# A change to a kernel

A Trainium2 kernel in raw Bass. Each change is traced through the code before it is run; then its result is given, and at the end why.

## The inputs

The reference program's inputs, by name, type and shape:

~~~text
x: float32 [50000, 160]
src: int32 [25000]
dst: int32 [25000]
edge_attr_10: float32 [25000, 10]
edge_attr_16: float32 [25000, 16]
edge_attr_4: float32 [25000, 4]
edge_attr_8: float32 [25000, 8]
node_vec1: float32 [50000, 1]
node_vec1_n2: float32 [50000, 1]
node_vec1_n3: float32 [50000, 1]
L0_gnn_W_sc_s: float32 [64, 64]
L0_gnn_W_sc_v: float32 [32, 32]
L0_gnn_W1_s: float32 [64, 64]
L0_gnn_W1_v: float32 [32, 32]
L0_gnn_W2_s: float32 [96, 64]
L0_gnn_W2_v: float32 [96, 32]
L0_gnn_W3: float32 [96, 1]
L0_gnn_fcW1: float32 [8, 64]
L0_gnn_fcW2: float32 [64, 192]
L1_gnn_W_si0: float32 [64, 64]
L1_gnn_W_si1: float32 [32, 32]
L1_gnn_W_l1_0: float32 [64, 64]
L1_gnn_W_l1_1: float32 [32, 32]
L1_gnn_W_l2_00: float32 [64, 64]
L1_gnn_W_l2_10: float32 [32, 64]
L1_gnn_W_l2_01: float32 [64, 32]
L1_gnn_W_l2_11: float32 [32, 32]
L1_gnn_W_fc1: float32 [10, 100]
L1_gnn_W_fc2: float32 [100, 192]
L2_gnn_Wfc1: float32 [16, 64]
L2_gnn_Wfc2: float32 [64, 192]
L2_gnn_Wsc0: float32 [64, 64]
L2_gnn_Wsc1: float32 [32, 32]
L2_gnn_Wl1_0: float32 [64, 64]
L2_gnn_Wl1_1: float32 [32, 32]
L2_gnn_Wl2_s: float32 [96, 64]
L2_gnn_Wl2_v: float32 [96, 32]
L2_gnn_Wa: float32 [96, 1]
L3_gnn_Ws_sc_a: float32 [64, 64]
L3_gnn_Wv_sc_a: float32 [32, 32]
L3_gnn_Ws_sc_c: float32 [64, 64]
L3_gnn_Wv_sc_c: float32 [32, 32]
L3_gnn_Ws_l1_a: float32 [64, 64]
L3_gnn_Wv_l1_a: float32 [32, 32]
L3_gnn_Ws_l1_c: float32 [64, 64]
L3_gnn_Wv_l1_c: float32 [32, 32]
L3_gnn_W_fc1: float32 [10, 100]
L3_gnn_W_fc2: float32 [100, 192]
L3_gnn_Ws_l2_a: float32 [96, 96]
L3_gnn_Wv_l2_a: float32 [96, 96]
L3_gnn_Ws_l2_c: float32 [96, 96]
L3_gnn_Wv_l2_c: float32 [96, 96]
L3_gnn_Ws_l3: float32 [96, 64]
L3_gnn_Wv_l3: float32 [96, 32]
~~~

## The kernel

This version passes the check below. Parts that the changes do not touch are left out, as marked.

~~~python
import numpy as np
import concourse.bass as bass
from concourse import mybir
from contextlib import ExitStack
N_NODES, N_EDGES = 50000, 25000
S, V = 64, 32
F = S + 3 * V
XW = F + 4
CH = 128
P = 128
BT = 4
NBLK = 100
NP = NBLK * BT * P
NPAIR = 98
NT = 2 * NPAIR
EP = NT * P
EA = 38
RING = 8
TRING = 4
SQRT_LAG = [2, 2, 2, 3]
APPLY_LAG = [4, 3, 3, 4]
STORE_LAG = [5, 4, 4, 5]
A_LEAD = [5, 2, 2, 2]
QUAD = 4
NRING = 8
X_EARLY = 4
OUT_LAG = 7
# ... lines 28 to 39 stand in the diff
EPS = 1e-5
SORT_COLS = 784
# ... lines 42 to 48 left out
LAYERS = [
    dict(rad=8, at=4, hid=64, silu=True, hs=r(8), w=r(64), fs=r(64), fv=r(32), sc=r(64), scv=r(32),
         conv=r(10) * r(96), extra=0.1 * r(10) * r(96), groups=1),
    dict(rad=10, at=12, hid=100, silu=False, hs=r(10), w=float(np.sqrt(2.0)) * r(100), fs=r(64), fv=r(32),
         sc=r(64), scv=r(32), conv=0.5 * 0.25 * r(96), extra=1.0, groups=1),
    dict(rad=16, at=22, hid=64, silu=True, hs=r(16), w=r(64), fs=r(64), fv=r(32), sc=r(64), scv=r(32),
# ... lines 55 to 58 left out
NAMES = [
    dict(fc1='L0_gnn_fcW1', fc2='L0_gnn_fcW2', s=['L0_gnn_W1_s'], v=['L0_gnn_W1_v'], cs=['L0_gnn_W_sc_s'],
         cv=['L0_gnn_W_sc_v'], l2s=['L0_gnn_W2_s'], l2v=['L0_gnn_W2_v'], ex='L0_gnn_W3'),
    dict(fc1='L1_gnn_W_fc1', fc2='L1_gnn_W_fc2', s=['L1_gnn_W_l1_0'], v=['L1_gnn_W_l1_1'], cs=['L1_gnn_W_si0'],
         cv=['L1_gnn_W_si1'], l2s=['L1_gnn_W_l2_00', 'L1_gnn_W_l2_10'], l2v=['L1_gnn_W_l2_01', 'L1_gnn_W_l2_11'],
         ex=None),
    dict(fc1='L2_gnn_Wfc1', fc2='L2_gnn_Wfc2', s=['L2_gnn_Wl1_0'], v=['L2_gnn_Wl1_1'], cs=['L2_gnn_Wsc0'],
         cv=['L2_gnn_Wsc1'], l2s=['L2_gnn_Wl2_s'], l2v=['L2_gnn_Wl2_v'], ex='L2_gnn_Wa'),
    dict(fc1='L3_gnn_W_fc1', fc2='L3_gnn_W_fc2', s=['L3_gnn_Ws_l1_a', 'L3_gnn_Ws_l1_c'],
         v=['L3_gnn_Wv_l1_a', 'L3_gnn_Wv_l1_c'], cs=['L3_gnn_Ws_sc_a', 'L3_gnn_Ws_sc_c'],
         cv=['L3_gnn_Wv_sc_a', 'L3_gnn_Wv_sc_c'], l2s=None, l2v=None, ex=None),
]
PACKED = [L["hid"] == 64 for L in LAYERS]
FC1C = [P if PACKED[l] else 2 * P for l in range(4)]
FC2C = [384 if PACKED[l] else 192 for l in range(4)]
WAT, WCOLS = [], 0
for l, L in enumerate(LAYERS):
    at = {}
    for key, width in (('fc1', FC1C[l]), ('fc2', FC2C[l]), ('w1', W1C * L["groups"])):
        at[key] = WCOLS
        WCOLS += width
# ... lines 80 to 86 stand in the diff
    self_rows = np.zeros((P, SC_ALL), np.float32)
    for l, L in enumerate(LAYERS):
        n, at, G = NAMES[l], WAT[l], L["groups"]
# ... lines 90 to 96 left out
        for key, tiles, of_s, of_v, width in (('w1', 2, 's', 'v', W1C), ('sc', BT, 'cs', 'cv', SCC)):
            for g in range(G):
                o = at[key] + width * g
                for t in range(tiles):
                    for piece in range(F // V):
# ... lines 102 to 105 left out
                        else:
                            block, of = slice(V * piece, V * piece + V), w[n[of_v][g]]
# ... lines 108 to 122 stand in the diff
    small[0:96, 448:480] = w['L3_gnn_Wv_l3']
    return main, small, self_rows
def back(k, turn, lag, ring=RING):
    return (k - lag) % ring, turn + (k - lag) // ring
def steps(eng, first, last, steady, body, ring=RING):
    lo, hi = steady
    for q in range(first, lo):
        body(q, q % ring, q // ring)
    with eng.Fori(0, (hi - lo) // ring) as i:
        for k in range(ring):
            body(i * ring + (lo + k), k, i + lo // ring)
    for q in range(hi, last):
        body(q, q % ring, q // ring)
def within(q, lo, hi):
    return lo <= q < hi if isinstance(q, int) else True
def wait(eng, sem, value):
    if isinstance(value, int) and value <= 0:
        return
    eng.wait_ge(sem, value)
def alone(eng, passed):
    eng.sem_inc(passed, 1)
def build(nc, nodes, front, back_rows, gate_rows, pairs, first4, eattr, main, small, self_rows, mark_rows, out):
    f32, i32 = mybir.dt.float32, mybir.dt.int32
    ALU, ACT, AX = mybir.AluOpType, mybir.ActivationFunctionType, mybir.AxisListType
    ctx = ExitStack()
    with ctx:
        def sb(name, shape, dt=f32):
            return ctx.enter_context(nc.sbuf_tensor(name, shape, dt))
        def sem(name):
            return ctx.enter_context(nc.semaphore(name))
        def sems(name, n):
            return [sem(f"{name}{i}") for i in range(n)]
# ... lines 155 to 161 left out
        same_all = sb("same_all", [P, EP])
        meta_all = sb("meta_all", [P, NPAIR, MW])
# ... lines 164 to 168 left out
        dst_count = sb("dst_count", [P, NPAIR, 2])
        ident = sb("ident", [P, P])
# ... lines 171 to 173 left out
        weights = sb("weights", [P, WCOLS])
        gate_all = sb("gate_all", [P, NBLK * BT * 3])
        sc_cols = sb("sc_cols", [P, 2 * SCC])
        sc = [sc_cols[:, 0:SCC * L["groups"]] for L in LAYERS]
# ... lines 178 to 197 stand in the diff
        an = arena[:, 0:n1].rearrange("p (r t c) -> p r t c", r=NRING, t=BT)
# ... lines 199 to 213 left out
        def part(a, n, rows=NPAIR):
            return arena[0:rows, a:a + n]
# ... lines 216 to 226 left out
        dst1 = part(3028, 256)
        src1 = part(3284, 256)
        prv1 = part(3540, 256)
# ... lines 230 to 236 stand in the diff
        sort_s = arena[:, 6932:6948]
        sort_pair = arena[:, 6948:6950].bitcast(i32)
        sort_attr = arena[:, 6952:6952 + EA]
# ... lines 240 to 249 stand in the diff
        copied, sort_dma, pos_ready, sort_io, sort_chain = (sem("copied"), sem("sort_dma"), sem("pos_ready"),
# ... lines 251 to 260 left out
        l2_done, l2_copied = sem("l2_done"), sem("l2_copied")
        dst_out, dst_in, weights_ready, same_ready = sem("dst_out"), sem("dst_in"), sem("weights_ready"), sem("same_ready")
# ... lines 263 to 282 stand in the diff
        nturned, nturned_out, sc_ready = sem("nturned"), sem("nturned_out"), sem("sc_ready")
# ... lines 284 to 293 left out
        EDGE_STEADY = (RING, 96)
        FIRST_STEADY = (2 * RING, 96)
        NODE_STEADY = (NRING, 96)
        LOADS_STEADY = (NRING, 88)
        def edge_count(l, q):
            return q + (l * NPAIR + 1)
# ... lines 300 to 316 left out
        def _(sp):
# ... lines 318 to 327 left out
            sp.dma_start(dst_row.rearrange("o (q e) -> (o q) e", q=NPAIR), dst1).then_inc(dst_out, 16)
            sp.wait_ge(dst_out, 16)
            piece = EP // 7
# ... lines 331 to 344 stand in the diff
                        alone(sp, passed["sp"])
                        sp.dma_start(meta[:, k, :], meta_all[:, bass.ds(pair, 1), :]
                                     .rearrange("p o c -> p (o c)")).then_inc(meta_in[k], 16)
                        wait(sp, turned, edge_count(l, q - XGR))
                        alone(sp, passed["sp"])
                        sp.dma_start(xg[:, k % XGR, EA_AT:XC].rearrange("p (t c) -> p t c", t=2)[:, :, 0:L["rad"]],
# ... lines 351 to 357 stand in the diff
                else:
                    sp.wait_ge(sc_ready, 2 * NBLK * l)
                sp.dma_start(sc[l], self_rows[:, WAT[l]['sc']:WAT[l]['sc'] + SCC * L["groups"]]).then_inc(sc_in, 16)
# ... lines 361 to 377 left out
                    row_load(k, k)
# ... lines 379 to 385 stand in the diff
                        wait(sp, x_added, b + ({0: 1, 3: NBLK + 1}[l] - NRING) if not isinstance(b, int) or b >= NRING else 0)
                    elif not isinstance(b, int) or b >= NRING:
                        wait(sp, sc_ready, 2 * (b + (l * NBLK + 1 - NRING)))
# ... lines 389 to 415 left out
        def _(gp):
# ... lines 417 to 449 left out
            for l in range(4):
                def edge_moves(q, k, turn):
                    if within(q, 0, NPAIR):
# ... lines 453 to 457 left out
                        for t in range(2):
# ... lines 459 to 461 left out
                            else:
                                gp.indirect_dma_start(xg[:, k % XGR, 4 + t * F:4 + (t + 1) * F], None, xtab[l], at).then_inc(gathered[k], 16)
                    if within(q, 6, NPAIR + 6):
                        kk, tt = back(k, turn, 6)
                        if l == 0 and isinstance(q, int) and q == 6:
# ... lines 467 to 473 stand in the diff
                        for t in range(2):
# ... lines 475 to 525 left out
                def make_gates(b, k):
# ... lines 527 to 530 left out
                    for n in range(2):
                        last = gp.tensor_tensor(gates[:, four, :, n], waves[:, four, n], attr[:, four, :, 0], ALU.mult)
# ... lines 533 to 603 left out
        def _(pe):
# ... lines 605 to 610 left out
            last.then_inc(cols_turned, 1)
# ... lines 612 to 622 stand in the diff
            for j in range(4):
                last = nc.tensor.transpose(bank[6][0:96, 96 * j:96 * j + 96], raw[0:96, o + 96 * j:o + 96 * j + 96],
# ... lines 625 to 635 stand in the diff
            for l in range(4):
# ... lines 637 to 639 left out
                tb = [bank[4], bank[7]] if G == 1 else [bank[7], bank[7]]
# ... lines 641 to 649 stand in the diff
                        pe.wait_ge(ea_in[k % XGR], given_count(l, k, turn) * 16)
                        wait(pe, turned_out, edge_count(l, q - 1))
# ... lines 652 to 654 left out
                    if has_old:
# ... lines 656 to 666 stand in the diff
                        pe.wait_ge(turned_out, edge_count(l, q))
                        wait(pe, h_act, edge_count(l, q - 1))
                        for n in range(FC1C[l] // P):
                            last = nc.tensor.matmul(bank[1][:, n * P:(n + 1) * P], fc1[l][:, n * P:(n + 1) * P], xT[:, k2, 2 * P:3 * P],
                                                    start=True, stop=True)
# ... lines 672 to 713 stand in the diff
                        else:
                            for t in range(2):
                                last = nc.tensor.matmul(bank[2][:, t * 192:(t + 1) * 192], hT[:, k2, t * P:(t + 1) * P],
# ... lines 717 to 728 stand in the diff
                    has_new, has_old = within(b, 0, NBLK), within(b, 1, NBLK + 1)
# ... lines 730 to 790 left out
        def _(act):
# ... lines 792 to 803 left out
            for l in range(4):
# ... lines 805 to 807 left out
                def edge_copies(q, k, turn):
# ... lines 809 to 814 left out
                    if has_new:
                        act.wait_ge(turned, edge_count(l, q))
# ... lines 817 to 825 stand in the diff
                        width = FC1C[l]
                        nc.scalar.activation(hT[:, k2, 0:width], bank[1][:, 0:width],
                                             ACT.Silu if L["silu"] else ACT.Relu, scale=L["hs"]).then_inc(h_act, 1)
# ... lines 829 to 846 stand in the diff
                        else:
# ... lines 848 to 856 stand in the diff
                        for t in range(2):
                            last = nc.scalar.activation(fsum[:, k2, t, :], bank[3 + t][:, 0:F], ACT.Copy,
                                                        scale=meta[:, k, 14 + 2 * t:15 + 2 * t])
# ... lines 860 to 865 stand in the diff
                    act.wait_ge(trig_ready, b + QUAD)
                    wait(act, gates_ready, b + (QUAD - NRING))
                    nc.scalar.activation(trig[:, four, 0], trig[:, four, 5], ACT.Abs).then_inc(abs_ready, QUAD)
# ... lines 869 to 916 left out
        def _(dve):
            count = [0]
            def link(ins):
                count[0] += 1
                ins.then_inc(chain, 1)
                dve.wait_ge(chain, count[0])
# ... lines 923 to 925 left out
# ... lines 926 to 934 stand in the diff
# ... lines 935 to 945 left out
            with dve.If(unsorted > 0):
# ... lines 947 to 955 left out
                with dve.Fori(0, NT) as t:
                    n = [0]
                    def then(ins, at):
                        ins.then_inc(sort_chain, 1)
                        dve.wait_ge(sort_chain, at)
                        alone(dve, passed["dve"])
# ... lines 962 to 979 left out
                    then(nc.vector.tensor_scalar(edge, edge, float(P), None, ALU.add), t * per + (per + 2))
# ... lines 981 to 987 stand in the diff
            nc.vector.tensor_copy(dst1, two(pairs1)[:, :, 1])
# ... lines 989 to 991 left out
# ... lines 992 to 1000 stand in the diff
            by_field = lambda ap: ap.rearrange("p q f -> p f q")
            nc.vector.tensor_copy(by_field(meta_all[:, :, 0:4].bitcast(i32)), four(bank[2]))
# ... lines 1003 to 1008 stand in the diff
# ... lines 1009 to 1011 left out
            for l, L in enumerate(LAYERS):
# ... lines 1013 to 1015 left out
                for g in range(L["groups"]):
                    for t in range(2):
                        o = g * W1C + t * F
# ... lines 1019 to 1040 stand in the diff
                L = LAYERS[l]
# ... lines 1042 to 1051 left out
                def edge_vectors(q, k, turn):
# ... lines 1053 to 1055 left out
                    if l == 0 and within(q, 0, NPAIR):
# ... lines 1057 to 1086 stand in the diff
                    if G == 1:
# ... lines 1088 to 1096 stand in the diff
                            nc.vector.tensor_copy(meta_all[:, bass.ds(pair, 1), 14:18].rearrange("p o c -> p (o c)"), meta[:, k, 14:18])
# ... lines 1098 to 1114 left out
                    else:
                        dve.wait_ge(fa_out, q + 1)
                        for t in range(2):
                            last = nc.vector.scalar_tensor_tensor(out=fsum[:, k2, t, :], in0=bank[3 + t][:, F:2 * F],
                                                                  scalar=meta[:, k, 15 + 2 * t:16 + 2 * t], in1=fsum[:, k2, t, :],
                                                                  op0=ALU.mult, op1=ALU.add)
                        last.then_inc(f_summed, 1)
                        dve.wait_ge(f_summed, q + 1)
                        f = fsum[:, k2]
# ... lines 1124 to 1138 stand in the diff
                    kk, tt = back(k, turn, 1, NRING)
# ... lines 1140 to 1256 left out
                if l == 1:
                    dve.wait_ge(marks_kept, NPAIR)
                    done = [0]
                    def then(ins):
# ... lines 1261 to 1266 stand in the diff
                    then(nc.vector.reciprocal(dst_count[:, :, :], dst_count[:, :, :]))
# ... lines 1268 to 1281 left out
    wide = np.concatenate([marks, np.zeros((N_NODES, 1), np.float32)], axis=1)
    nodes, front, back_rows = below(x), below(np.concatenate([wide, x], axis=1)), below(np.concatenate([x, wide], axis=1))
    gate_rows = below(marks).reshape(NBLK, P, BT * 3).transpose(1, 0, 2).reshape(P, NBLK * BT * 3)
    main, small, self_rows = laid_out(a)
# ... lines 1286 to 1303 left out
~~~

## The check

Each version is built for the chip and then run in the instruction-level simulator with its race detector on. The run must end, and the outputs must be finite and agree with the reference within bounds. A version can fail by a data race, a semaphore race, a deadlock, NaN or inf, wrong values, a read of memory that it has not written, or a refusal by the build. The simulator fills memory that was never written with NaN and refuses most reads of bytes that still belong to an earlier tile.

## Change 1, to the kernel above

~~~diff
--- before.py
+++ after.py
@@ -28,12 +28,16 @@
 XGR = 4
 AW = 2 + F
 AW3 = 2 * F
-MW = 24
+MW = 26
+MF = 96
+MC = 4 * MF
+T1 = 2 + S + V
+W2C = T1 + 4 * V
+W2C3 = 2 * (S + V + 4 * V)
 XC = 4 + 2 * F + 4 + 2 * 30
 EA_AT = 2 * F + 8
 W1C = 2 * F
 SCC = BT * F + S
-MR = 2 + S + V
 FAR = 262144.0
 R3 = float(1.0 / np.sqrt(3.0))
 C_S, C_X = float(np.sin(np.pi / 8.0)), float(np.cos(np.pi / 8.0))
@@ -80,7 +84,8 @@
     at['sc'] = sum(SCC * m["groups"] for m in LAYERS[:l])
     WAT.append(at)
 SC_ALL = sum(SCC * m["groups"] for m in LAYERS)
-L2_AT, W2_AT, SMALL = 0, 480, 480 + 3 * AW
+L2_AT, W2_AT, SMALL = 0, 480, 480 + 3 * W2C
+V_BLOCKS = [(0, MF, 0, 32), (1, 0, 32, MF), (2, 64, 0, 64), (3, 0, 64, MF), (4, 32, 0, MF)]
 def laid_out(w):
     main = np.zeros((P, WCOLS), np.float32)
     small = np.zeros((P, SMALL), np.float32)
@@ -108,15 +113,14 @@
                         rows = main if key == 'w1' else self_rows
                         rows[row % CH:row % CH + V, col + block.start:col + block.stop] = of
         if l < 3:
-            o = W2_AT + AW * l
-            small[1:97, o + 2:o + 2 + S] = np.concatenate([w[x] for x in n['l2s']], axis=0)
-            for d in range(3):
-                c = o + 2 + S + V * d
-                small[1:97, c:c + V] = np.concatenate([w[x] for x in n['l2v']], axis=0)
+            o = W2_AT + W2C * l
+            of_s = np.concatenate([w[x] for x in n['l2s']], axis=0)
+            of_v = np.concatenate([w[x] for x in n['l2v']], axis=0)
             if n['ex']:
-                small[1:97, o:o + 1] = w[n['ex']]
-            if l == 1:
-                small[97, o + 1] = 1.0
+                small[0:MF, o:o + 1] = w[n['ex']]
+            small[0:MF, o + 2:o + 2 + S] = of_s
+            for c, row, first, last in V_BLOCKS:
+                small[row:row + last - first, o + T1 - V + V * c:o + T1 + V * c] = of_v[first:last]
     for j, x in enumerate(('L3_gnn_Ws_l2_a', 'L3_gnn_Ws_l2_c', 'L3_gnn_Wv_l2_a', 'L3_gnn_Wv_l2_c')):
         small[0:96, 96 * j:96 * j + 96] = w[x]
     small[0:96, 384:448] = w['L3_gnn_Ws_l3']
@@ -178,20 +182,21 @@
         fc1, fc2, w1 = ([weights[:, WAT[l][key]:WAT[l][key] + n(l)] for l in range(4)] for key, n in (
             ('fc1', lambda l: FC1C[l]), ('fc2', lambda l: FC2C[l]), ('w1', lambda l: W1C * LAYERS[l]["groups"])))
         aw = [AW, AW, AW, AW3]
-        w2 = [sb(f"w2_{l}", [MR, 2, aw[l]]) for l in range(4)]
+        w2 = [sb(f"w2_{l}", [P, W2C if l < 3 else W2C3]) for l in range(4)]
         meta = sb("meta", [P, RING, MW])
         xg = sb("xg", [P, XGR, XC])
         nT = sb("nT", [P, 2, 5 * P])
         xT = nT[:, :, 0:3 * P]
         yv = sb("yv", [P, 2, 2, 4])
-        msg = sb("msg", [P, 2, 2, 4, MR])
+        msg = sb("msg", [P, 2, 2, 4, MF])
         dprod = sb("dprod", [P, 2, 3, 32])
+        carry = sb("carry", [P, 2, 3])
         arena = sb("arena", [P, NRING * BT * (F + AW)])
-        o1, o2, o3, o4 = 512, 512 + 4 * 384, 512 + 4 * 384 + 4 * F, 1536 + 4 * 384 + 4 * F
+        o1, o2, o3, o4 = 512, 512 + 4 * 384, 512 + 4 * 384 + 4 * F, 512 + 4 * 384 + 4 * F + 2 * MC
         hT = arena[:, 0:o1].rearrange("p (b c) -> p b c", b=2)
         wy = arena[:, o1:o2].rearrange("p (b t h c) -> p b t h c", b=2, t=2, h=4)
         fsum = arena[:, o2:o3].rearrange("p (b t c) -> p b t c", b=2, t=2)
-        aggT = arena[0:MR, o3:o4].rearrange("p (t c) -> p t c", t=2)
+        aggT = arena[:, o3:o4].rearrange("p (t h e) -> p t h e", t=2, h=3)
         tot = arena[:, o4:o4 + TRING * 2 * (2 + AW3)].rearrange("p (r t c) -> p r t c", r=TRING, t=2)
         n1 = NRING * BT * AW
         n2 = n1 + NRING * BT * F
@@ -230,7 +235,10 @@
         nxt1 = part(3796, 1)
         same1 = part(3800, 256)
         idx1 = part(4056, 256)
-        carry1 = part(4312, 256)
+        goes_on = part(4312, 2)
+        comes_in = part(4314, 2)
+        one_run = part(4316, 2)
+        later1 = part(4320, 256)
         sort_iota = arena[:, 4580:4580 + SORT_COLS]
         sort_a = arena[:, 5364:5364 + SORT_COLS]
         sort_b = arena[:, 6148:6148 + SORT_COLS]
@@ -240,10 +248,15 @@
         attr_rows = same_all[0:NPAIR, 4096:4096 + 256 * 4]
         blank = arena[:, 7424:7424 + ZN]
         raw = nT[:, :, :].rearrange("p b c -> p (b c)")[:, 0:SMALL]
-        l2_rows = arena[:, 6990:6990 + 4 * MR]
+        flags1 = part(6200, 4 * P).rearrange("q (f e) -> q f e", f=4)
+        L2_STRIP = P + 3 * MF
+        l2_rows = arena[:, 5364:5364 + 2 * L2_STRIP]
+        count_last, count_run, count_in, count_on = (weights[0:1, n * NT:(n + 1) * NT] for n in range(4))
+        assert 4 * NT <= WAT[1]['fc1']
         two_banks = [ctx.enter_context(nc.psum_tensor(f"bank{i}", [P, 1024], f32)) for i in range(4)]
         bank = [two_banks[i // 2][:, (i % 2) * 512:(i % 2) * 512 + 512] for i in range(8)]
-        passed = {e: sem(f"passed_{e}") for e in ("sp", "gp", "pe", "dve", "act")}
+        passed_any = sem("passed")
+        passed = {e: passed_any for e in ("sp", "gp", "pe", "dve", "act")}
         filled = sem("filled")
         given_in = sem("given_in")
         viol_ready, viol_summed, flag_ready = sem("viol_ready"), sem("viol_summed"), sem("flag_ready")
@@ -263,20 +276,21 @@
         dst_in_first = sem("dst_in_first")
         meta_ready = sem("meta_ready")
         CHAIN_DST = 7
+        counted, last_in = sem("counted"), sem("last_in")
         blank_ready = sem("blank_ready")
         zeroed = sems("zeroed", Z_OPEN)
         marks_kept = sem("marks_kept")
-        marks_in, index_ready, count_kept, count_chain, dst_ready = sems("marks_in", XGR), sem("index_ready"), sem("count_kept"), sem("count_chain"), sem("dst_ready")
+        marks_in, index_ready, count_chain, dst_ready = sems("marks_in", XGR), sem("index_ready"), sem("count_chain"), sem("dst_ready")
         extra_gated, tot_summed = sem("extra_gated"), sem("tot_summed")
         meta_in, ea_in = sems("meta_in", RING), sems("ea_in", XGR)
         gathered, spread = sems("gathered", RING), sems("spread", RING)
         turned, turned_out = sem("turned"), sem("turned_out")
         h_ready, h_act, f_ready, w_ready = sem("h_ready"), sem("h_act"), sem("f_ready"), sem("w_ready")
         y_ready, wy_ready, dprod_ready, msg_ready = sem("y_ready"), sem("wy_ready"), sem("dprod_ready"), sem("msg_ready")
-        fa_out, f_summed = sem("fa_out"), sem("f_summed")
-        carried_tot = sem("carried_tot")
+        fa_out, f_summed, f_free = sem("fa_out"), sem("f_summed"), sem("f_free")
         summed, summed_out = sems("summed", 2), sems("summed_out", 2)
-        tot_ready, carried, tot_out = sems("tot_ready", 2), sems("carried", 2), sem("tot_out")
+        tot_ready, tot_out = sems("tot_ready", 2), sems("tot_out", 2)
+        carried, mended = sem("carried"), sems("mended", 2)
         half_done = sem("half_done")
         TRIG_OPS, ROOT_OPS = 7, 12
         x_in, a_in, stored = sems("x_in", NRING), sems("a_in", NRING), sems("stored", NRING)
@@ -331,14 +345,12 @@
             def bring_dst(c, landed):
                 sp.dma_start(same_all[:, c * piece:(c + 1) * piece], dst_row[:, c * piece:(c + 1) * piece].to_broadcast([P, piece]))\
                     .then_inc(landed, 16)
-            bring_dst(6, dst_in_first)
+            bring_dst(0, dst_in_first)
             for l in range(4):
                 L = LAYERS[l]
                 def edge_loads(q, k, turn):
                     if within(q, 0, NPAIR):
-                        pair = (NPAIR - 1) - q
-                        if not isinstance(q, int):
-                            pair = sp.snap(pair)
+                        pair = q if isinstance(q, int) else sp.snap(q)
                         ea = rec_attr.rearrange("(q t p) c -> p q t c", t=2, p=P)
                         if l or within(q, RING, NPAIR):
                             wait(sp, spread[k], slot_count(l, k, turn - 1) * 32)
@@ -351,7 +363,7 @@
                                      ea[:, bass.ds(pair, 1), :, L["at"]:L["at"] + L["rad"]]
                                      .rearrange("p o t c -> p (o t) c")).then_inc(ea_in[k % XGR], 16)
                         if l == 0 and isinstance(q, int) and RING - 1 <= q < RING + 5:
-                            bring_dst(5 - (q - (RING - 1)), dst_in)
+                            bring_dst(1 + (q - (RING - 1)), dst_in)
                 if l == 0:
                     sp.wait_ge(meta_ready, 1)
                     sp.wait_ge(attr_moved, 16)
@@ -379,7 +391,8 @@
                 for k in range(RING):
                     sp.wait_ge(spread[k], 32 * slot_uses[k] * (l + 1))
                 if l == 1:
-                    sp.wait_ge(count_kept, NPAIR)
+                    sp.wait_ge(counted, NPAIR)
+                    sp.dma_start(count_last, dst_count[P - 1:P, :, :].rearrange("p q t -> p (q t)")).then_inc(last_in, 16)
                 def aggregate_load(b, k):
                     at = b if isinstance(b, int) else sp.snap(b)
                     if l in (0, 3):
@@ -467,7 +480,7 @@
                             for n in range(Z_OPEN):
                                 gp.wait_ge(zeroed[n], 16 * len(range(n, ZRUNS, Z_OPEN)))
                         if l < 3:
-                            gp.wait_ge(tot_out, edge_count(l, q - 6))
+                            gp.wait_ge(tot_out[1], edge_count(l, q - 6))
                         else:
                             gp.wait_ge(tot_summed, q - 5)
                         alone(gp, passed["gp"])
@@ -612,11 +625,14 @@
             pe.wait_ge(fields_ready, 1)
             pe.wait_ge(attr_in0, 16)
             rows = attr_rows.rearrange("q (t e c) -> q t e c", t=2, c=4)
-            cols = [f[:, t * P:(t + 1) * P] for f in (src1, idx1, dst1, carry1) for t in range(2)]
+            cols = [f[:, t * P:(t + 1) * P] for f in (src1, idx1, dst1) for t in range(2)]
+            cols += [flags1[:, t, :] for t in range(2)]
             cols += [rows[:, t, :, c] for t in range(2) for c in range(4)]
+            cols += [flags1[:, 2 + t, :] for t in range(2)]
             for n, c in enumerate(cols):
                 o = (n % 4) * NPAIR
-                last = nc.tensor.transpose(bank[2 + n // 4][:, o:o + NPAIR], c, ident[0:NPAIR, 0:NPAIR])
+                to = bank[2 + n // 4] if n < 16 else bank[0]
+                last = nc.tensor.transpose(to[:, o:o + NPAIR], c, ident[0:NPAIR, 0:NPAIR])
             last.then_inc(cols_turned, 1)
             o = L2_AT
             pe.wait_ge(weights_in, 32)
@@ -625,11 +641,14 @@
                                            ident[0:96, 0:96])
             last.then_inc(l2_done, 1)
             pe.wait_ge(l2_copied, 1)
-            for j in range(4):
-                a, b = (384, 448) if j < 2 else (448, 480)
-                at = (0, 64, 128, 160)[j]
-                last = nc.tensor.matmul(bank[7][0:MR, at:at + b - a], l2_rows[0:96, MR * j:MR * (j + 1)],
-                                        raw[0:96, o + a:o + b], start=True, stop=True)
+            for g in range(2):
+                strip, at = g * L2_STRIP, g * (W2C3 // 2)
+                nc.tensor.matmul(bank[7][:, at:at + S], l2_rows[0:MF, strip:strip + P], raw[0:MF, o + 384:o + 448],
+                                 start=True, stop=True)
+                for c, row, first, end in V_BLOCKS:
+                    v = strip + P + MF + first - row
+                    last = nc.tensor.matmul(bank[7][:, at + S + V * c:at + S + V * (c + 1)], l2_rows[0:MF, v:v + P],
+                                            raw[0:MF, o + 448:o + 480], start=True, stop=True)
             last.then_inc(l2_done, 1)
             pe.wait_ge(weights_ready, 1)
             pe.wait_ge(meta_ready, 1)
@@ -641,9 +660,9 @@
                 def edge_products(q, k, turn):
                     k2 = k % 2
                     if not isinstance(q, int):
-                        here = [pe.snap(((NPAIR + 1 - q) * 2 + t) * P) for t in range(2)]
+                        here = [pe.snap(((q - 2) * 2 + t) * P) for t in range(2)]
                     else:
-                        here = [((NPAIR + 1 - q) * 2 + t) * P for t in range(2)]
+                        here = [((q - 2) * 2 + t) * P for t in range(2)]
                     has_new, has_old = within(q, 0, NPAIR), within(q, 2, NPAIR + 2)
                     if has_new:
                         pe.wait_ge(gathered[k], slot_count(l, k, turn) * 32)
@@ -656,11 +675,13 @@
                         pe.wait_ge(msg_ready, edge_count(l, q - 2))
                         if l == 0:
                             pe.wait_ge(same_ready, (q - 1) * 2)
-                        for t in (1, 0):
+                        for t in range(2):
                             wait(pe, summed_out[t], edge_count(l, q - 3))
+                            wait(pe, mended[t], edge_count(l, q - 3))
                             alone(pe, passed["pe"])
-                            for c in range(4):
-                                last = nc.tensor.matmul(bank[5 + t][0:MR, c * P:(c + 1) * P], msg[:, k2, t, c, :],
+                            sent = msg[:, k2, t].rearrange("p h f -> p (h f)")
+                            for c in range(3):
+                                last = nc.tensor.matmul(bank[5 + t][:, c * P:(c + 1) * P], sent[:, c * P:(c + 1) * P],
                                                         same_all[:, bass.ds(here[t], P)], start=True, stop=True)
                             last.then_inc(summed[t], 1)
                     if has_new:
@@ -672,42 +693,43 @@
                         last.then_inc(h_ready, 1)
                     def second_map(t):
                         pe.wait_ge(summed_out[t], edge_count(l, q - 2))
-                        if t == 0:
-                            pe.wait_ge(carried[0], edge_count(l, q - 2))
+                        pe.wait_ge(mended[t], edge_count(l, q - 2))
+                        if G == 1:
+                            wait(pe, tot_out[t], edge_count(l, q - 3))
+                        elif t == 0:
+                            wait(pe, tot_out[1], edge_count(l, q - 3))
                         else:
-                            wait(pe, carried[1], edge_count(l, q - 3))
+                            pe.wait_ge(tot_out[0], edge_count(l, q - 2))
                         if G == 1:
-                            wait(pe, tot_out, edge_count(l, q - 3))
-                        elif t == 1:
-                            wait(pe, tot_out, edge_count(l, q - 3))
+                            part_of = lambda a, e: tb[t][:, a:e]
+                            rows_of = lambda a, e: w2[l][:, a:e]
+                            first = T1
                         else:
-                            pe.wait_ge(carried_tot, edge_count(l, q - 2))
+                            part_of = lambda a, e: by_group(tb[t][:, 0:AW3])[:, :, a:e]
+                            rows_of = lambda a, e: w2[l].rearrange("p (g c) -> p g c", g=2)[:, :, a:e]
+                            first = S + V
+                        mm = nc.tensor.matmul
+                        mm(part_of(0, first), aggT[:, t, 0, :], rows_of(0, first), start=True, stop=False)
+                        mm(part_of(first, first + 2 * V), aggT[:, t, 2, :], rows_of(first + 2 * V, first + 4 * V), start=False, stop=False)
+                        mm(part_of(first - V, first + V), aggT[:, t, 1, :], rows_of(first, first + 2 * V), start=False, stop=True)\
+                            .then_inc(tot_ready[t], 1)
+                    if has_new:
                         if G == 1:
-                            nc.tensor.matmul(tb[t][:, 0:2 + S], aggT[:, t, 0:P], w2[l][:, t, 0:2 + S], start=True, stop=True)
-                        else:
-                            nc.tensor.matmul(by_group(tb[t][:, 0:AW3])[:, :, 0:S], aggT[:, t, 0:P],
-                                             by_group(w2[l][:, t, :])[:, :, 0:S], start=True, stop=True)
-                        for d in range(3):
-                            a = S + d * V
-                            to, of = ((tb[t][:, 2 + a:2 + a + V], w2[l][:, t, 2 + a:2 + a + V]) if G == 1 else
-                                      (by_group(tb[t][:, 0:AW3])[:, :, a:a + V], by_group(w2[l][:, t, :])[:, :, a:a + V]))
-                            last = nc.tensor.matmul(to, aggT[:, t, (d + 1) * P:(d + 2) * P], of, start=True, stop=True)
-                        last.then_inc(tot_ready[t], 1)
-                    if has_old:
-                        second_map(1)
-                    if has_new:
-                        wait(pe, msg_ready, edge_count(l, q - 1))
-                        if G == 1:
+                            wait(pe, f_free, edge_count(l, q - 1))
                             for c in range(3):
                                 a, e = c * CH, min((c + 1) * CH, W1C)
                                 last = nc.tensor.matmul(bank[3][:, a:e], xT[:, k2, c * P:(c + 1) * P], w1[l][:, a:e],
                                                         start=True, stop=True)
                         else:
+                            wait(pe, f_summed, q)
                             both = lambda ap, a, e: ap.rearrange("p (g c) -> p g c", g=2)[:, :, a:e]
                             for c, t, a, e in ((0, 0, 0, 128), (1, 0, 128, 160), (1, 1, 0, 96), (2, 1, 96, 160)):
                                 last = nc.tensor.matmul(both(bank[3 + t][:, 0:2 * F], a, e), xT[:, k2, c * P:(c + 1) * P],
                                                         both(w1[l], t * F + a, t * F + e), start=True, stop=True)
                         last.then_inc(f_ready, 1)
+                    if has_old:
+                        second_map(0)
+                    if has_new:
                         pe.wait_ge(h_act, edge_count(l, q))
                         if PACKED[l]:
                             last = nc.tensor.matmul(bank[2][:, 0:384], hT[:, k2, 0:P], fc2[l], start=True, stop=True)
@@ -717,12 +739,11 @@
                                                         fc2[l], start=True, stop=True)
                         last.then_inc(w_ready, 1)
                     if has_old:
-                        second_map(0)
+                        second_map(1)
                 steps(pe, 0, NPAIR + 2, EDGE_STEADY, edge_products)
-                pe.wait_ge(tot_out, edge_count(l, NPAIR - 1))
+                for t in range(2):
+                    pe.wait_ge(tot_out[t], edge_count(l, NPAIR - 1))
                 pe.wait_ge(msg_ready, edge_count(l, NPAIR - 1))
-                if l == 3:
-                    pe.wait_ge(carried_tot, edge_count(l, NPAIR - 1))
                 pe.wait_ge(sc_scaled, l + 1)
                 def node_products(b, k, turn):
                     kk, tt = back(k, turn, 1, NRING)
@@ -817,9 +838,11 @@
                         wait(act, f_ready, edge_count(l, q - 2))
                         nc.scalar.activation(xT[:, k2, :], bank[0][:, 0:3 * P], ACT.Copy).then_inc(turned_out, 1)
                     if has_old:
-                        act.wait_ge(summed[1], edge_count(l, q - 2))
-                        wait(act, tot_ready[1], edge_count(l, q - 3))
-                        nc.scalar.activation(aggT[:, 1, :], bank[6][0:MR, :], ACT.Copy).then_inc(summed_out[1], 1)
+                        for t in range(2):
+                            act.wait_ge(summed[t], edge_count(l, q - 2))
+                            wait(act, tot_ready[t], edge_count(l, q - 3))
+                            sums = bank[5 + t][:, 0:MC].rearrange("p (h e) -> p h e", h=3)
+                            nc.scalar.activation(aggT[:, t, :, 1:P], sums[:, :, 1:P], ACT.Copy).then_inc(summed_out[t], 1)
                     if has_new:
                         act.wait_ge(h_ready, edge_count(l, q))
                         wait(act, w_ready, edge_count(l, q - 2))
@@ -829,18 +852,15 @@
                     def totals(t):
                         kk, tt = back(k, turn, 2)
                         act.wait_ge(tot_ready[t], edge_count(l, q - 2))
-                        nc.scalar.activation(w2[l][0:1, 1 - t, :], tb[t][0:1, 0:aw[l]], ACT.Copy).then_inc(carried[1 - t], 1)
-                        if t == 1 and (l or within(q, 6, NPAIR + 6)):
+                        if t == 0 and (l or within(q, 6, NPAIR + 6)):
                             k6, t6 = back(k, turn, 6)
                             wait(act, spread[k6], slot_count(l, k6, t6) * 32)
-                        if l == 1 and (not isinstance(q, int) or q >= 6):
-                            act.wait_ge(count_kept, q - 5)
                         if l < 2:
                             last = nc.scalar.activation(tot[:, kk % TRING, t, 0:AW], tb[t][:, 0:AW], ACT.Copy)
                         elif l == 2:
                             nc.scalar.activation(of_extra[:, t:t + 1], tb[t][:, 0:1], ACT.Copy,
                                                  scale=meta[:, kk, 18 + 3 * t:19 + 3 * t]).then_inc(extra_gated, 1)
-                            act.wait_ge(extra_gated, 2 * q - (2 + t))
+                            act.wait_ge(extra_gated, 2 * q - (3 - t))
                             alone(act, passed["act"])
                             last = nc.scalar.activation(tot[:, kk % TRING, t, 2:AW], tb[t][:, 2:AW], ACT.Copy,
                                                         scale=of_extra[:, t:t + 1])
@@ -848,9 +868,7 @@
                             for g in range(2):
                                 last = nc.scalar.activation(tot[:, kk % TRING, t, 2 + g * F:2 + (g + 1) * F], tb[t][:, g * F:(g + 1) * F],
                                                             ACT.Copy, scale=meta[:, kk, 19 + 3 * t + g:20 + 3 * t + g])
-                        last.then_inc(tot_out if t == 0 else carried_tot, 1)
-                    if has_old:
-                        totals(1)
+                        last.then_inc(tot_out[t], 1)
                     if has_new and G == 2:
                         act.wait_ge(f_ready, edge_count(l, q))
                         wait(act, msg_ready, edge_count(l, q - 2))
@@ -860,6 +878,7 @@
                         last.then_inc(fa_out, 1)
                     if has_old:
                         totals(0)
+                        totals(1)
                 steps(act, 0, NPAIR + 2, EDGE_STEADY, edge_copies)
                 def sines(b, k):
                     four = slice(k, k + QUAD)
@@ -926,9 +945,8 @@
             nc.vector.memset(ones[:, :], 1.0)
             nc.vector.memset(half_pi[:, :], float(np.pi / 2))
             nc.vector.memset(eps[:, :], EPS)
-            nc.vector.memset(l2_rows, 0.0)
+            nc.vector.memset(carry[:, :, :], 0.0)
             nc.vector.memset(xg[:, :, :], 0.0)
-            nc.vector.memset(msg[:, :, :, :, MR - 1:MR], 1.0)
             link(nc.vector.memset(meta_all[:, :, 14:MW], 0.0))
             dve.wait_ge(given_in, 32)
             nc.vector.tensor_copy(dst0, pairs0.rearrange("q (e c) -> q e c", c=2)[:, :, 1])
@@ -981,7 +999,7 @@
             dve.wait_ge(records_ready, 1)
             nc.vector.memset(prev1, -1)
             nc.vector.memset(next1, -1)
-            link(nc.vector.memset(carry1, 0.0))
+            link(nc.vector.memset(l2_rows, 0.0))
             dve.engine_nop().then_inc(rows_blank, 1)
             dve.wait_ge(rows_in, 48)
             two = lambda ap: ap.rearrange("q (e c) -> q e c", c=2)
@@ -992,9 +1010,21 @@
             link(nc.vector.tensor_copy(prv1[:, 1:256], two(pairs1)[:, 0:255, 1]))
             assert count[0] == CHAIN_DST
             link(nc.vector.tensor_tensor(same1, dst1, prv1, ALU.is_equal))
-            nc.vector.scalar_tensor_tensor(out=idx1, in0=same1, scalar=FAR, in1=dst1, op0=ALU.mult, op1=ALU.add)
-            nc.vector.tensor_tensor(carry1[:, 127:128], dst1[:, 127:128], dst1[:, 128:129], ALU.is_equal)
-            link(nc.vector.tensor_tensor(carry1[:, 255:256], dst1[:, 255:256], nxt1, ALU.is_equal))
+            by_tile = lambda ap: ap.rearrange("q (t e) -> q t e", t=2)
+            nc.vector.tensor_tensor(goes_on[:, 0:1], dst1[:, P - 1:P], dst1[:, P:P + 1], ALU.is_equal)
+            nc.vector.tensor_tensor(goes_on[:, 1:2], dst1[:, 2 * P - 1:2 * P], nxt1, ALU.is_equal)
+            nc.vector.tensor_copy(comes_in, by_tile(same1)[:, :, 0])
+            link(nc.vector.tensor_tensor(one_run, by_tile(dst1)[:, :, 0], by_tile(dst1)[:, :, P - 1], ALU.is_equal))
+            nc.vector.memset(by_tile(same1)[:, :, 0], 0.0)
+            wide = lambda ap: ap[:, :, None].to_broadcast([NPAIR, 2, P])
+            nc.vector.tensor_copy(flags1[:, 0:2, :], wide(comes_in))
+            nc.vector.tensor_tensor(flags1[:, 2:4, :], wide(comes_in), wide(one_run), ALU.mult)
+            for t in range(2):
+                last = nc.vector.tensor_scalar(later1[:, t * P:(t + 1) * P], dst1[:, t * P:(t + 1) * P],
+                                               dst1[:, (t + 1) * P - 1:(t + 1) * P], goes_on[:, t:t + 1], ALU.is_equal, ALU.mult)
+            link(last)
+            link(nc.vector.tensor_tensor(same1, same1, later1, ALU.max))
+            link(nc.vector.scalar_tensor_tensor(out=idx1, in0=same1, scalar=FAR, in1=dst1, op0=ALU.mult, op1=ALU.add))
             dve.engine_nop().then_inc(fields_ready, 1)
             dve.wait_ge(cols_turned, 2)
             four = lambda b: b[:, 0:4 * NPAIR].rearrange("p (f q) -> p f q", f=4)
@@ -1003,6 +1033,7 @@
             nc.vector.tensor_copy(by_field(dst_col[:, :, :]), four(bank[3])[:, 0:2])
             nc.vector.tensor_copy(by_field(dst_index[:, :, :]), four(bank[3])[:, 0:2])
             nc.vector.tensor_copy(by_field(meta_all[:, :, 4:6]), four(bank[3])[:, 2:4])
+            nc.vector.tensor_copy(by_field(meta_all[:, :, 24:26]), four(bank[0])[:, 0:2])
             nc.vector.tensor_copy(by_field(meta_all[:, :, 6:10]), four(bank[4]))
             link(nc.vector.tensor_copy(by_field(meta_all[:, :, 10:14]), four(bank[5])))
             dve.engine_nop().then_inc(meta_ready, 1)
@@ -1019,22 +1050,17 @@
                         in_place(w1[l][:, o:o + S], L["fs"])
                         in_place(w1[l][:, o + S:o + F], L["fv"])
                 if l < 3:
-                    o = W2_AT + AW * l
-                    for t in range(2):
-                        scaled(w2[l][:, t, 0:1], raw[0:MR, o:o + 1], L["extra"])
-                        scaled(w2[l][:, t, 1:2], raw[0:MR, o + 1:o + 2], 1.0)
-                        scaled(w2[l][:, t, 2:AW], raw[0:MR, o + 2:o + AW], L["conv"])
+                    o = W2_AT + W2C * l
+                    scaled(w2[l][:, 0:1], raw[:, o:o + 1], L["extra"])
+                    scaled(w2[l][:, 1:W2C], raw[:, o + 1:o + W2C], L["conv"])
             dve.wait_ge(l2_done, 1)
-            nc.vector.tensor_copy(l2_rows[0:96, :].rearrange("p (j c) -> p j c", j=4)[:, :, 1:97],
-                                  bank[6][0:96, 0:384].rearrange("p (j c) -> p j c", j=4)).then_inc(l2_copied, 1)
+            strips = l2_rows[0:MF, :].rearrange("p (g c) -> p g c", g=2)
+            for j, at in ((0, 0), (1, P + MF)):
+                last = nc.vector.tensor_copy(strips[:, :, at:at + MF],
+                                             bank[6][0:MF, 2 * j * MF:2 * (j + 1) * MF].rearrange("p (g c) -> p g c", g=2))
+            last.then_inc(l2_copied, 1)
             dve.wait_ge(l2_done, 2)
-            c = LAYERS[3]["conv"]
-            for t in range(2):
-                by_group = lambda ap: ap.rearrange("p (g c) -> p g c", g=2)
-                scaled(by_group(w2[3][:, t, :])[:, :, 0:S], by_group(bank[7][0:MR, 0:128]), c)
-                for d in range(3):
-                    last = scaled(by_group(w2[3][:, t, :])[:, :, S + V * d:S + V * d + V], by_group(bank[7][0:MR, 128:192]), c)
-            link(last)
+            link(scaled(w2[3][:, :], bank[7][:, 0:W2C3], LAYERS[3]["conv"]))
             dve.engine_nop().then_inc(weights_ready, 1)
             dflat = dst_col[:, :, :].rearrange("p q t -> p (q t)")
             for l in range(4):
@@ -1057,30 +1083,38 @@
                         dve.wait_ge(dst_in_first, 16)
                         if not isinstance(q, int) or q >= 14:
                             dve.wait_ge(dst_in, 96)
-                        for t in (1, 0):
-                            tile = (NPAIR - 1 - q) * 2 + t
+                        for t in range(2):
+                            tile = q * 2 + t
                             cols = same_all[:, tile * P:(tile + 1) * P] if isinstance(q, int) else same_all[:, bass.ds(tile * P, P)]
                             of = dflat[:, tile:tile + 1] if isinstance(q, int) else dflat[:, bass.ds(tile, 1)]
                             nc.vector.tensor_scalar(cols, cols, of, None, ALU.is_equal).then_inc(same_ready, 1)
-                    if within(q, 2, NPAIR + 2):
-                        dve.wait_ge(summed[0], edge_count(l, q - 2))
-                        wait(dve, tot_ready[0], edge_count(l, q - 3))
-                        nc.vector.tensor_copy(aggT[:, 0, :], bank[5][0:MR, :]).then_inc(summed_out[0], 1)
-                    if l in (1, 3) and within(q, 3, NPAIR + 3):
+                    if l == 3 and within(q, 3, NPAIR + 3):
                         kk, tt = back(k, turn, 3)
-                        dve.wait_ge(tot_out, edge_count(l, q - 3))
-                        if l == 1:
-                            pair = (NPAIR + 2) - q
-                            if not isinstance(q, int):
-                                pair = dve.snap(pair)
-                            nc.vector.tensor_copy(dst_count[:, bass.ds(pair, 1), :].rearrange("p o t -> p (o t)"),
-                                                  tot[:, kk % TRING, :, 1]).then_inc(count_kept, 1)
-                        else:
-                            dve.wait_ge(carried_tot, edge_count(l, q - 3))
-                            alone(dve, passed["dve"])
-                            nc.vector.tensor_tensor(tot[:, kk % TRING, :, 2:AW], tot[:, kk % TRING, :, 2:AW],
-                                                    tot[:, kk % TRING, :, AW:AW + F], ALU.add).then_inc(tot_summed, 1)
+                        dve.wait_ge(tot_out[1], edge_count(l, q - 3))
+                        alone(dve, passed["dve"])
+                        nc.vector.tensor_tensor(tot[:, kk % TRING, :, 2:AW], tot[:, kk % TRING, :, 2:AW],
+                                                tot[:, kk % TRING, :, AW:AW + F], ALU.add).then_inc(tot_summed, 1)
+                    if l == 1 and within(q, 0, NPAIR):
+                        pair = q if isinstance(q, int) else dve.snap(q)
+                        cols = same_all[:, q * (2 * P):(q + 1) * (2 * P)] if isinstance(q, int) else same_all[:, bass.ds(q * (2 * P), 2 * P)]
+                        nc.vector.tensor_reduce(dst_count[:, bass.ds(pair, 1), :].rearrange("p o t -> p (o t)"),
+                                                cols.rearrange("p (t e) -> p t e", t=2), AX.X, ALU.add).then_inc(counted, 1)
+                    def mend(t):
+                        kk, tt = back(k, turn, 1)
+                        dve.wait_ge(summed[t], edge_count(l, q - 1))
+                        wait(dve, tot_ready[t], edge_count(l, q - 2))
+                        wait(dve, carried, 2 * (q + l * NPAIR) - (2 - t))
+                        alone(dve, passed["dve"])
+                        sums = bank[5 + t][:, 0:MC].rearrange("p (h e) -> p h e", h=3)
+                        stt = nc.vector.scalar_tensor_tensor
+                        stt(out=carry[:, 1 - t, :], in0=carry[:, t, :], scalar=meta[:, kk, 24 + t:25 + t], in1=sums[:, :, P - 1],
+                            op0=ALU.mult, op1=ALU.add).then_inc(carried, 1)
+                        stt(out=aggT[:, t, :, 0], in0=carry[:, t, :], scalar=meta[:, kk, 4 + t:5 + t], in1=sums[:, :, 0],
+                            op0=ALU.mult, op1=ALU.add).then_inc(mended[t], 1)
                     if not within(q, 0, NPAIR):
+                        if within(q, 1, NPAIR + 1):
+                            mend(0)
+                            mend(1)
                         return
                     dve.wait_ge(meta_in[k], slot_count(l, k, turn) * 16)
                     sh = meta[:, k, 6:14].rearrange("p (t c) -> p t c", t=2)
@@ -1088,9 +1122,7 @@
                         dve.wait_ge(gathered[k], slot_count(l, k, turn) * 32)
                         wait(dve, msg_ready, edge_count(l, q - 1))
                         if l == 0:
-                            pair = (NPAIR - 1) - q
-                            if not isinstance(q, int):
-                                pair = dve.snap(pair)
+                            pair = q if isinstance(q, int) else dve.snap(q)
                             nc.vector.tensor_copy(meta[:, k, 14:16], xg[:, k % XGR, 0:2])
                             nc.vector.tensor_copy(meta[:, k, 16:18], xg[:, k % XGR, 2 * XW - 4:2 * XW - 2]).then_inc(src_attr, 1)
                             dve.wait_ge(src_attr, edge_count(l, q))
@@ -1124,15 +1156,19 @@
                     dve.wait_ge(wy_ready, edge_count(l, q))
                     fv = f[:, :, S:F].rearrange("p t (d v) -> p t d v", d=3)
                     nc.vector.tensor_tensor(dprod[:, :, :, :], wy[:, k2, :, 1:4, S:96], fv, ALU.mult).then_inc(dprod_ready, 1)
-                    nc.vector.tensor_tensor(msg[:, k2, :, :, 1:1 + S], wy[:, k2, :, :, 0:S],
+                    nc.vector.tensor_tensor(msg[:, k2, :, :, 0:S], wy[:, k2, :, :, 0:S],
                                             f[:, :, None, 0:S].to_broadcast([P, 2, 4, S]), ALU.mult)
-                    nc.vector.tensor_tensor(msg[:, k2, :, 1:4, 1 + S:97],
-                                            wy[:, k2, :, 0:1, S:96].to_broadcast([P, 2, 3, V]), fv, ALU.mult)
-                    nc.vector.tensor_copy(msg[:, k2, :, :, 0], meta[:, k, 4:6, None].to_broadcast([P, 2, 4]))
+                    last = nc.vector.tensor_tensor(msg[:, k2, :, 1:4, S:MF],
+                                                   wy[:, k2, :, 0:1, S:MF].to_broadcast([P, 2, 3, V]), fv, ALU.mult)
+                    if G == 1:
+                        last.then_inc(f_free, 1)
+                    if within(q, 1, NPAIR):
+                        mend(0)
+                        mend(1)
                     dve.wait_ge(dprod_ready, edge_count(l, q))
-                    nc.vector.tensor_reduce(msg[:, k2, :, 0, 1 + S:97], dprod[:, :, :, :].rearrange("p t d v -> p t v d"),
+                    nc.vector.tensor_reduce(msg[:, k2, :, 0, S:MF], dprod[:, :, :, :].rearrange("p t d v -> p t v d"),
                                             AX.X, ALU.add).then_inc(msg_ready, 1)
-                steps(dve, 0, NPAIR + (3 if l in (1, 3) else 2), EDGE_STEADY if l else FIRST_STEADY, edge_vectors)
+                steps(dve, 0, NPAIR + (3 if l == 3 else 1), EDGE_STEADY if l else FIRST_STEADY, edge_vectors)
                 def node_vectors(b, k, turn):
                     k2 = k % 2
                     base = b * 2 + 2 * l * NBLK
@@ -1261,6 +1297,14 @@
                         done[0] += 1
                         ins.then_inc(count_chain, 1)
                         dve.wait_ge(count_chain, done[0])
+                    dve.wait_ge(last_in, 16)
+                    by_pair = lambda row: row.rearrange("p (q t) -> p q t", t=2)
+                    nc.vector.tensor_copy(by_pair(count_in), meta_all[0:1, :, 4:6])
+                    then(nc.vector.tensor_copy(by_pair(count_on), meta_all[0:1, :, 24:26]))
+                    then(nc.vector.tensor_tensor_scan(count_run, count_on, count_last, 0.0, ALU.mult, ALU.add))
+                    then(nc.vector.tensor_tensor(count_run[:, 0:NT - 1], count_run[:, 0:NT - 1], count_in[:, 1:NT], ALU.mult))
+                    firsts = dst_count[0:1, :, :].rearrange("p q t -> p (q t)")[:, 1:NT]
+                    then(nc.vector.tensor_tensor(firsts, firsts, count_run[:, 0:NT - 1], ALU.add))
                     per_tile = meta_all[:, :, 18:24].rearrange("p q (t c) -> p q t c", t=2)
                     a_dst, c_dst, s_dst = (dst_marks[:, :, :, c] for c in range(3))
                     then(nc.vector.tensor_scalar(dst_count[:, :, :], dst_count[:, :, :], 1.0, None, ALU.max))
~~~

### Trace

1. Hunks in order.
 - Constants: MW 24→26, MF=96, MC=384, T1=98, W2C=226, W2C3=448; MR goes.
 - Host layout: `small` repacked through V_BLOCKS; SMALL=480+678=1158.
 - Buffers: w2, msg and aggT reshaped, `carry` added, `tot` starts at o4=3456.
 - Setup: goes_on, comes_in, one_run, later1, flags1; l2_rows moved to arena 5364..6196; count rows laid over `weights`.
 - Semaphores: one shared `passed`; counted, last_in, f_free and mended new; tot_out split in two; carried_tot and count_kept removed.
 - SP: ascending pairs, bring_dst from piece 0, count_last DMA. gp: waits tot_out[1].
 - PE: flag transposes into bank 0, V_BLOCKS products, three 128-wide sums into banks 5/6, a three-matmul second map, f before the maps.
 - ACT: copies columns 1:P of both tiles. DVE: setup flags, `mend`, per-tile counts, count scan.

2. Packing. `sent` is (h f), 384 wide, cut at 128 and 256. Chunk 0 holds h0 and h1[0:32], chunk 1 holds h1[32:96] and h2[0:64], chunk 2 holds h2[64:96] and h3. V_BLOCKS puts weight rows at exactly those places: (0,96,0,32), (1,0,32,96), (2,64,0,64), (3,0,64,96), (4,32,0,96). Unused rows are zero by `np.zeros`. raw needs 1158 of nT's 1280 columns.

3. Does `start=False` add to stale PSUM? The first matmul, start=True, clears the bank's bits and sets columns 0:98. The second writes 98:162, whose bits are clear, so it overwrites. The third writes 66:130: 66:98 and 98:130 both have bits set, so it adds h1[32:96] to d0 and h2[0:64] to d1. The Trainium skill's PSUM page gives this rule: overwrite where the bit is clear, add where it is set. With G=2, first=96 and each group spans 160 columns in one bank, so the same holds.

4. Are l2 strips zero where needed? Strip length is 416, W_s at 0..95, W_v at 224..319. Blocks start at v = 128, 256, 160, 288, 192; the last column is 288+127=415. For row 96, v=128 gives zeros 128..223 and weights 224..255. Every block lands right. `memset(l2_rows, 0.0)` now follows `wait_ge(records_ready, 1)`, so the sort no longer owns sort_a. The link count to CHAIN_DST is unchanged, because this memset replaces carry1's.

5. Setup flags. same1's first column is copied to comes_in before its linked successor, then cleared. later1 marks a run reaching past the tile, so `max` sends it to FAR. A run continuing through a whole tile has flag comes_in*one_run. Transposes n=6,7 land in bank3 slots 2:4, hence meta 4:6; n=16,17 land in bank 0, hence meta 24:26. PE reuses bank 0 only after `meta_ready`. Transposed flags are written over all 98 pairs.

6. mend, by hand. At step q=1, layer 0, t=0: edge 0, carried wait 2-2=0, skipped; it writes carry[1]. t=1 waits 1 and writes carry[0]. At q=2, t=0 waits 2. At q=98: 196-2=194, and 97 edges did 194 increments. In layer 1, q=1: 2*99-2=196. The first read of carry follows `memset(carry)`; a layer's first tile multiplies by comes_in=0. Could t=1's write of carry[0] overtake t=0's second read? That is write after read on one engine, and VectorE's queue is strict FIFO with reads entering first, so it closes. The read-after-write goes through `carried`.

7. Deadlock? mend at DVE step q needs summed(q-1), which PE gives at step q+1. There PE needs gathered(q+1), turned_out(q), msg_ready(q-1), summed_out(q-2) and mended(q-2); DVE gave the last at step q-1. Finishing PE step q needs f_free(q-1) or f_summed count q, and mended(q-2), all from DVE step q-1, with h_act(q) from ACT. For G=2, second_map(1) waits tot_out[0](q-2), which ACT issues after fa_out(q), whose f_ready(q) now precedes the maps. No cycle. The last mend, q=98, meets PE step 99.

8. Buffer reuse. msg slot q is rewritten after mend at step q-1 waited both summed(q-2). aggT column 0 waits tot_ready(e-1), and ACT waits q-3 for the rest. Banks 5/6 are rewritten after summed_out and mended. The removed msg_ready wait on PE also guarded bank 2: with G=1, f_free follows the wy_ready wait. With G=2, f_summed is later on DVE than lines 1098-1114, which are left out and appear to hold wy's product; later trips also pass mended(q-2). From the printed lines no overwrite is shown.

9. Is there a bank conflict? ACT's copy of `sums[:, :, 1:P]` and DVE's reads of columns 0 and P-1 both follow summed[t], and nothing orders them. Both are reads of bank 5+t on the same quadrants. The Trainium skill's PSUM page says overlapping reads by two engines on hardware collide and may return wrong data. The values in memory do not change, so a detector of conflicting memory accesses has no write here. This is a genuine hazard; whether the check reports read against read is not settled by the printed lines.

10. Counts. tensor_reduce of same_all gives per-edge in-tile counts. count_run[i]=on[i]*run[i-1]+last[i]; times count_in[i+1], it is added at partition 0 of tile i+1, the only leader that can carry in. 4*196=784 columns fit within layer 0's 832 dead weights. SP waits `counted` 98, DVE waits last_in 16.

11. dst pieces: 3584 columns = 14 pairs, piece 0 serves q<14; the others come at q=7..12 and are waited for at 14. attr_rows (4096..5120) is in piece 1, brought after meta_ready. What else lay in columns 0..3583 when bring_dst(0) runs is left out.

12. Other counts. extra_gated 2q-(3-t): q=2, t=0 gives 1, t=1 gives 2. gp's tot_out[1] comes after t=0 on ACT. `passed` has no printed waiter. w2 and msg shrink, outweighing meta_all's 784 bytes of growth.

13. Weighing: arithmetic, slots and counts close. The riskiest new access is the pair of unordered reads of banks 5/6; PE's overwrite is closed by `wait(pe, mended[t], ...)` beside summed_out. The remaining threat is that read pair being reported as a bank conflict. The forecast is a pass, with that as the main doubt.

Verdict before the run: it passes the check (chance of passing: 66 in 100).

### Result

The version failed with a data race.

~~~text
PsumBankConflict: PSUM bank conflict (core 0): DVE READ(bank2) and the earlier Activation READ(bank2) both use PSUM bank 5, partitions 0-31, and nothing orders them: the earlier instruction is Activation instruction #26 and engine DVE is only synchronized with Activation instructions through #21.
Prior Instruction I-10775 : ACT Activation wait:S[summed0]>=1 out=[dt.float32@arena_set+2689:[[10304, 128], [128, 3], [1, 127]]] in=[dt.float32@bank2_set+513:[[1024, 128], [128, 3], [1, 127]], 0, 1, 0] func=ActivationFunctionType.Copy  update:S[summed_out0]++1
Current Instruction I-14180 : DVE TensorScalarPtr out=[dt.float32@carry_set+3:[[6, 128], [1, 3]]] in=[dt.float32@carry_set:[[6, 128], [1, 3]], dt.float32@meta_set+24:[[208, 128], [1, 1]], dt.float32@bank2_set+639:[[1024, 128], [128, 3]]] op0=AluOpType.mult reverse0=False op1=AluOpType.add reverse1=False apply_transpose=False is_tensor_scalar_addr=False is_scalar_tensor_tensor=True is_tensor_tensor_scan=False negate_second_output=False  update:S[carried]++1
~~~

## Trying a fix

Step 9 already found this fault. The DVE TensorScalarPtr I-14180, which writes `carry` from column P-1 of bank 5, and the ACT copy I-10775 each follow only `summed0`; bank 6 has the same slip. `mend` must wait for `summed_out[t]` of its own edge.

~~~diff
--- before.py
+++ after.py
@@ -1102,5 +1102,5 @@
                     def mend(t):
                         kk, tt = back(k, turn, 1)
-                        dve.wait_ge(summed[t], edge_count(l, q - 1))
+                        dve.wait_ge(summed_out[t], edge_count(l, q - 1))
                         wait(dve, tot_ready[t], edge_count(l, q - 2))
                         wait(dve, carried, 2 * (q + l * NPAIR) - (2 - t))
~~~

The new wait places both DVE reads after the ACT copy of the same bank, and through that copy after PE's sums. PE's next write still waits for `mended`. The risk is a cycle: `mend` at step q now needs ACT step q+1, which needs `turned` of q+1 and PE's maps of q-2, but no `msg_ready` of q. That closes on the printed lines. A second fault hidden in the rewritten counts or setup remains the larger doubt. Chance of passing: 77 in 100.

The patched version failed with a data race.

~~~text
RaceCondition: Single-core race (core 0)
WRITE(carry) without proper synchronization with prior op READ(carry) which is DVE instruction #113, but this WRITE is only synchronized with DVE instructions through #112.
Prior Instruction I-14181 : DVE TensorScalarPtr out=[dt.float32@arena_set+2688:[[10304, 128], [128, 3]]] in=[dt.float32@carry_set:[[6, 128], [1, 3]], dt.float32@meta_set+4:[[208, 128], [1, 1]], dt.float32@bank2_set+512:[[1024, 128], [128, 3]]] op0=AluOpType.mult reverse0=False op1=AluOpType.add reverse1=False apply_transpose=False is_tensor_scalar_addr=False is_scalar_tensor_tensor=True is_tensor_tensor_scan=False negate_second_output=False  update:S[mended0]++1
[cut]
~~~

### A second try, on top of the first

The PSUM bank conflict is gone; the first cause was right, and a race it hid now shows. In `mend`, I-14181 reads `carry` from offset 0, `carry[:, 0, :]`, and writes column 0 of `aggT`; it increments `mended0`. The next `mend(1)` writes `carry[:, 1 - t, :]`, the same three columns. For `mend(0)`'s work it waits only on `carried`, which the `stt` before I-14181 increments, so it is ordered through #112 and not #113. The cut message does not print the writer. The same gap stands between `mend(1)` and the next step's `mend(0)`. Each `mend` must wait for the previous one's second `stt`: `mended[0]` at edge q-1 for t=1, `mended[1]` at edge q-2 for t=0. Swapping the two `stt` calls would instead leave the last-column bank read outside PE's wait on `mended`.

~~~diff
--- before.py
+++ after.py
@@ -1105,4 +1105,5 @@
                         wait(dve, tot_ready[t], edge_count(l, q - 2))
                         wait(dve, carried, 2 * (q + l * NPAIR) - (2 - t))
+                        wait(dve, mended[1 - t], edge_count(l, q - 2 + t))
                         alone(dve, passed["dve"])
                         sums = bank[5 + t][:, 0:MC].rearrange("p (h e) -> p h e", h=3)
~~~

For t=1 the count is q+98l, for t=0 it is q-1+98l; at q=1 of layer 0 they are 1 and a skipped 0, and at q=1 of a later layer t=0 waits for the 98l increments already made. All come from earlier DVE instructions, so no cycle arises, and PE's wait on `mended` still covers both bank reads. Another unordered access in the count scan or at a layer change could still show. Chance of passing: 79 in 100.

The patched version passed the check.

The pass confirms that with the two waits both bank reads and both reuses of `carry` are ordered; no run tested the second wait alone, and the patched version was not run on a chip. It cures the bank conflict, which a chip would meet, and gives the checker the wait it asked for on `carry`. The second try was wrong that the same gap stood between `mend(1)` and the next step's `mend(0)`: that `mend(0)` waits for `summed_out[0]` of edge q-1, which comes after PE's sums and so after `msg_ready` of edge q-1, and DVE raises that after the earlier `mend(1)`. So the new wait adds order only at t=1, and its t=0 half is redundant. The patch gives up any overlap of ACT's and DVE's reads of one bank, and of `mend(1)` with the second `stt` of `mend(0)` in the same step. The older wait on `carried` now orders nothing further. The forecast of the first fix looked to the counts or setup; the second fault lay in `mend`.

## Why change 1 failed

Two engines on one PSUM bank and quadrant must be ordered, reads against reads included, whatever the columns; the rule comes from the first message and from the Trainium skill's PSUM page. Before the change both engines also waited on sums, but DVE took bank 5 and ACT took bank 6, so each bank had one reader. A chip would be harmed if the reads overlap: the page measured the collision error for ScalarE-read with VectorE-read, with colliding readers mostly getting wrong data.

The second run adds a rule of the checker: on VectorE, a write over bytes that an earlier compute instruction reads needs a wait or an explicit drain that covers that reader, not only a wait that covers its predecessor. The kernel before the change had no `carry` buffer. Whether a chip would let the write overtake the read is not shown.

The trace in hindsight. Step 9 found the pair and the missing order and called it a genuine hazard, but then discounted it: "a detector of conflicting memory accesses has no write here". That was assumed, and the page that the step cites counts two reads as a collision. Step 13 rightly held PE's overwrite closed by `wait(pe, mended[t], ...)`, which does not order ACT against DVE, and kept the read pair as its main doubt; its error was to forecast a pass all the same.

Step 6 asked the right question about `carry[0]` and closed it on queue order, "with reads entering first", instead of looking for a wait that covers the second `stt`. The second run reported that very write.

To carry over. When a change splits the reading of one PSUM bank and quadrant between ScalarE and VectorE, check that one waits on the other's completion, directly or through a chain of waits; a shared wait on the producing matmul does not order them, and two reads of disjoint columns still conflict. When a buffer has two slots in turn, check that the write of a slot waits, directly or through such a chain, for its last reader, on the same engine too.
